# A change to a kernel

A Trainium2 kernel in raw Bass. Each change is traced through the code before it is run; then its result is given, and at the end why.

## The inputs

From the reference program:

~~~python
kernel_name = 'mk_gps_d1_gnn_r8_82fce6'
~~~

The reference program's inputs, by name, type and shape:

~~~text
x: float32 [6250, 256]
src: int32 [106250]
dst: int32 [106250]
edge_attr_16: float32 [106250, 16]
L0_gnn_W1: float32 [256, 256]
L0_gnn_att_src1: float32 [8, 32]
L0_gnn_att_dst1: float32 [8, 32]
L0_gnn_W_e1: float32 [16, 256]
L0_gnn_att_e1: float32 [8, 32]
L0_gnn_b1: float32 [256]
L0_gnn_W2: float32 [256, 256]
L0_gnn_att_src2: float32 [8, 32]
L0_gnn_att_dst2: float32 [8, 32]
L0_gnn_W_e2: float32 [16, 256]
L0_gnn_att_e2: float32 [8, 32]
L0_gnn_b2: float32 [256]
L0_mix_W_qkv: float32 [256, 768]
L0_mix_b_qkv: float32 [768]
L0_mix_W_out: float32 [256, 256]
L0_mix_b_out: float32 [256]
L0_ffn_router_w1: float32 [256, 128]
L0_ffn_router_b1: float32 [128]
L0_ffn_router_w2: float32 [128, 6]
L0_ffn_router_b2: float32 [6]
L0_ffn_expert_w1: float32 [6, 256, 256]
L0_ffn_expert_b1: float32 [6, 256]
L0_ffn_expert_w2: float32 [6, 256, 256]
L0_ffn_expert_b2: float32 [6, 256]
L0_ffn_expert_w3: float32 [6, 256, 256]
L0_ffn_expert_b3: float32 [6, 256]
~~~

## The kernel

This version passes the check below. Parts that the changes do not touch are left out, as marked.

~~~python
from contextlib import ExitStack
import numpy as np
import concourse.bass as bass
from concourse import mybir
F32 = mybir.dt.float32
BF16 = mybir.dt.bfloat16
I32 = mybir.dt.int32
U32 = mybir.dt.uint32
ALU = mybir.AluOpType
ACT = mybir.ActivationFunctionType
AX = mybir.AxisListType
P = 128
N = 6250
E = 106250
F = 256
H = 8
# ... lines 17 to 21 left out
GT = P // H
NG = -(-E // (P * GT))
T = NG * GT
EP = T * P
ROW = F + 2 * H
L = 2 * T
NFIX = -(-T // P)
# ... lines 29 to 33 left out
CH = 2 * P
# ... lines 35 to 39 left out
def clear_semaphores(nc, sems):
# ... lines 41 to 46 left out
def build(nc, x, src_t, dst_t, dst_g, first_row, last_row, edge_b, W1, as1, ad1, We1, ae1, b1, W2, as2, ad2, We2,
          ae2, b2, Wqkv, bqkv, Wout, bout, rw1, rb1, rw2, rb2, ew1, eb1, ew2, eb2, ew3, eb3, out):
    with ExitStack() as top:
        def sb(name, shape, dt=F32, ctx=top):
            return ctx.enter_context(nc.sbuf_tensor(name, shape, dt))
        def pb(name, shape, ctx):
            return ctx.enter_context(nc.psum_tensor(name, shape, F32))
        def sem(name, ctx):
# ... lines 55 to 60 stand in the diff
        same = sb("same", [P, NG, P + 1], BF16)
        ends = sb("ends", [P, NG, 2, 2])
        begins = sb("begins", [P, L + 1], BF16)
        ends_sep = sb("ends_sep", [P, L + 1], BF16)
        ends_same = sb("ends_same", [P, L + 1], BF16)
        parts = sb("parts", [P, T, 2, 2])
        src_sb = sb("src_sb", [P, T + GT], I32)
        rel = sb("rel", [P, T])
# ... lines 69 to 74 stand in the diff
        wedge = sb("wedge", [P, 2, H, H])
        gbias = sb("gbias", [P, 2, 2])
        wq = sb("wq", [P, 2, F])
        bq = sb("bq", [P, F])
        vw = sb("vw", [P, 2, F])
# ... lines 80 to 82 left out
        prepare(nc, sb, pb, sem, locals())
        blocks(nc, sb, pb, sem, locals())
        for layer in range(2):
            edges(nc, sb, pb, sem, locals())
            join(nc, sb, pb, sem, locals())
        node = nc.dram_tensor("node", (NP, MW), F32).ap()
        mid = nc.dram_tensor("mid", (NP, MW), F32).ap()
# ... lines 90 to 95 left out
        front(nc, sb, pb, sem, locals())
        dispatch(nc, sb, pb, sem, locals())
        experts(nc, sb, pb, sem, locals())
def prepare(nc, sb, pb, sem, v):
    ident, sep, same = v["ident"], v["sep"], v["same"]
    begins, ends_sep, ends_same, fix_rows = v["begins"], v["ends_sep"], v["ends_same"], v["fix_rows"]
    src_sb, rel, islast, first_sb = v["src_sb"], v["rel"], v["islast"], v["first_sb"]
    row_iota, hsel = v["row_iota"], v["hsel"]
    wext, wedge, gbias = v["wext"], v["wedge"], v["gbias"]
    wq, bq, vw, bvw, cst = v["wq"], v["bq"], v["vw"], v["bvw"], v["cst"]
    with ExitStack() as ctx:
        def tmp(name, shape, dt=F32):
            return sb(name, shape, dt, ctx)
        dst_sb = tmp("dst_sb", [P, T], I32)
        first_b = tmp("first_b", [P, T], I32)
        last_b = tmp("last_b", [P, T], I32)
        dg = tmp("dg", [P, NG, P], I32)
        pcol = tmp("pcol", [P, 1], I32)
# ... lines 114 to 123 left out
        means = tmp("means", [P, 4])
        wv = tmp("wv", [P, 2, F])
        wvT = tmp("wvT", [P, 2, F])
        wo = tmp("wo", [P, 2, F])
        bv = tmp("bv", [P, 2])
# ... lines 129 to 134 stand in the diff
        s_in = sem("prep_in", ctx)
        s_iota = sem("prep_iota", ctx)
        s_same = sem("prep_same", ctx)
        s_sep = sem("prep_sep", ctx)
        s_ready = sem("prep_ready", ctx)
# ... lines 140 to 146 stand in the diff
            loads.append((to, of))
        load(dst_sb[:], v["dst_t"])
        load(src_sb[:, 0:T], v["src_t"])
        load(first_b[:], v["first_row"].broadcast_to((P, T)))
        load(last_b[:], v["last_row"].broadcast_to((P, T)))
        load(first_sb[:], v["first_row"])
        for b in range(NFIX):
            n = min(P, T - b * P)
            load(fix_rows[0:n, b:b + 1], v["first_row"][:, b * P:b * P + n].rearrange("a p -> p a"))
        for k in range(GT):
            load(dg[H * k:H * k + H], v["dst_g"][:, k, :].unsqueeze(0).broadcast_to((H, NG, P)))
        for l in range(2):
            W, a_s, a_d, W_e, a_e = ((v[f"{n}{l + 1}"]) for n in ("W", "as", "ad", "We", "ae"))
            load(wext[:, :, l, 0:F], W.rearrange("(a p) f -> p a f", p=P))
            for j, a in enumerate((a_s, a_d, a_e)):
                load(att[:, 3 * l + j, :], a.rearrange("(a h) c -> a (h c)", a=1).broadcast_to((P, F)))
# ... lines 163 to 168 left out
        load(bq[:], bqkv[:, 0:F].broadcast_to((P, F)))
        load(wv[:], Wqkv[:, 2 * F:3 * F].rearrange("(a p) f -> p a f", p=P))
        load(wo[:], v["Wout"].rearrange("(a p) f -> p a f", p=P))
        load(bo[:], v["bout"].rearrange("(a f) -> a f", a=1).broadcast_to((P, F)))
        for a in range(2):
            load(bv[:, a:a + 1], v["bqkv"].rearrange("(a p b) -> a p b", p=P, b=1)[4 + a])
        @block.sync
        def _(sp):
            for to, of in loads[0::2]:
                sp.dma_start(to, of).then_inc(s_in, 16)
        @block.scalar
# ... lines 180 to 185 stand in the diff
            nc.gpsimd.iota(irow[:], pattern=[[1, P]], base=0, channel_multiplier=0).then_inc(s_iota, 1)
            nc.gpsimd.iota(ihead[:].rearrange("p a (h c) -> p a h c", c=C), pattern=[[4, 2], [1, 4], [0, C]],
                           base=0, channel_multiplier=0).then_inc(s_iota, 1)
            nc.gpsimd.memset(cst[:, 0:1], -0.5)
            nc.gpsimd.memset(cst[:, 1:2], 0.5)
            nc.gpsimd.memset(cst[:, 2:4], 0.0)
            nc.gpsimd.memset(ones[:], 1.0).then_inc(s_iota, 1)
            pool.wait_ge(s_same, 1)
            nc.gpsimd.tensor_scalar(sep[:], same[:], BIG, -BIG, ALU.mult, ALU.add).then_inc(s_sep, 1)
        @block.vector
        def _(vec):
            vec.wait_ge(s_iota, 4)
            nc.vector.tensor_single_scalar(bits[:, 0:1], pcol[:], 3, ALU.logical_shift_right)
# ... lines 199 to 204 stand in the diff
            nc.vector.tensor_copy(bitsf[:, 0:3], bits[:])
            vec.drain()
            nc.vector.tensor_scalar(ident[:], row_iota[:], bitsf[:, 3:4], None, ALU.is_equal)
            nc.vector.tensor_scalar(bmask[:], row_iota[:, 0:H], bitsf[:, 2:3], None, ALU.is_equal)
            nc.vector.tensor_scalar(hsel[:], headf[:], bitsf[:, 1:2], None, ALU.is_equal)
            vec.wait_ge(s_in, 16 * len(loads))
            nc.vector.tensor_tensor(rel[:], dst_sb[:], first_b[:], ALU.subtract)
            nc.vector.tensor_tensor(islast[:], dst_sb[:], last_b[:], ALU.is_equal)
            nc.vector.memset(src_sb[:, T:T + GT], 0)
# ... lines 214 to 219 left out
            nc.vector.tensor_tensor(begins[:, 2:L:2], first_b[:, 1:T], last_b[:, 0:T - 1], ALU.not_equal)
            nc.vector.tensor_tensor(same[:, :, 1:P], dg[:, :, 1:P], dg[:, :, 0:P - 1], ALU.is_equal).then_inc(s_same, 1)
# ... lines 222 to 224 left out
            for l in range(2):
                for j, to in ((0, wext[:, :, l, F:F + H]), (1, wext[:, :, l, F + H:ROW])):
                    nc.vector.tensor_tensor(prod[:], wext[:, :, l, 0:F],
                                            att[:, 3 * l + j, :].unsqueeze(1).broadcast_to((P, 2, F)), ALU.mult)
# ... lines 229 to 235 left out
                nc.vector.tensor_tensor(wedge[:, l], we_h[:, l, :].unsqueeze(1).broadcast_to((P, H, H)),
                                        bmask[:].unsqueeze(2).broadcast_to((P, H, H)), ALU.mult)
# ... lines 238 to 247 left out
            nc.vector.memset(means[:, 3:4], 0.0).then_inc(s_ready, 1)
            vec.wait_ge(s_t, 1)
            nc.vector.tensor_copy(wvT[:], tp[:].rearrange("p (b f) -> p b f", b=2)).then_inc(s_tc, 1)
            vec.wait_ge(s_mm, 1)
            nc.vector.tensor_copy(vw[:], mm0[:].rearrange("p (b f) -> p b f", b=2))
            nc.vector.tensor_tensor(bvw[:], mm1[:, 0:F], bo[:], ALU.add)
        @block.tensor
        def _(pe):
            pe.wait_ge(s_ready, 1)
            for b in range(2):
# ... lines 258 to 263 stand in the diff
                    nc.tensor.matmul(mm0[:, a * F:a * F + F], wvT[:, b, a * P:a * P + P], wo[:, b, :],
                                     start=(b == 0), stop=(b == 1))
            for b in range(2):
                last = nc.tensor.matmul(mm1[:, 0:F], bvb[:, b, :], wo[:, b, :], start=(b == 0), stop=(b == 1))
            last.then_inc(s_mm, 1)
def blocks(nc, sb, pb, sem, v):
    ident, wext, cst = v["ident"], v["wext"], v["cst"]
    vw, kvw, x = v["vw"], v["kvw"], v["x"]
    table = v["table"][0]
    with ExitStack() as ctx:
        def tmp(name, shape, dt=F32):
            return sb(name, shape, dt, ctx)
# ... lines 276 to 303 left out
        turn = pb("turn", [P, 512], ctx)
        ps_row = [pb(f"ps_row{b}", [P, 512], ctx) for b in range(2)]
        ps_k = pb("ps_k", [P, 512], ctx)
        ps_kx = [pb(f"ps_kx{a}", [P, 512], ctx) for a in range(2)]
        ps_end = pb("ps_end", [P, 512], ctx)
        names = ("w_in", "x0", "x1", "mv", "rstd", "xn", "turned", "copied", "rectified", "row", "rowc", "k", "kc", "k2", "k2r",
                 "kx", "out0", "out1", "setup", "fin", "fins", "finp", "mask")
        s = {n: sem("blk_" + n, ctx) for n in names}
        ctx.callback(clear_semaphores, nc, list(s.values()))
        block = ctx.enter_context(nc.Block())
        def run(eng, step):
            for n in range(5):
                step(n, n % 4, n // 2)
            with eng.Fori(1, NCH // 4 - 1) as i:
                for k in range(1, 5):
                    step(4 * i + k, k % 4, 2 * i + k // 2)
            for n in range(NCH - 4, NCH):
                step(n, n % 4, n // 2, more=n < NCH - 1)
        @block.sync
        def _(sp):
            sp.dma_start(wk[:], v["Wqkv"][:, F:2 * F].rearrange("(a p) f -> p a f", p=P)).then_inc(s["w_in"], 16)
            sp.dma_start(bk[:], v["bqkv"].rearrange("(a f) -> a f", a=1)[:, F:2 * F].broadcast_to((P, F))).then_inc(s["w_in"], 16)
# ... lines 326 to 328 left out
            def fetch(n, q):
                sp.wait_ge(s["xn"], n + 1)
                sp.dma_start(xb[:, q], x[bass.ds(n * CH, CH), :].rearrange("(b p) f -> p b f", p=P)).then_inc(s[f"x{q}"], 16)
# ... lines 332 to 336 left out
        def _(pool):
            nc.gpsimd.iota(inode[:], pattern=[[P, NB]], base=0, channel_multiplier=1).then_inc(s["mask"], 1)
            with pool.Fori(0, NCH) as n:
                pool.wait_ge(s["mv"], n + 1)
                nc.gpsimd.tensor_tensor(rstd[:], epsb[:], cst[:, 0:1].broadcast_to((P, 2)), ALU.pow).then_inc(s["rstd"], 1)
            pool.wait_ge(s["fin"], 1)
            nc.gpsimd.tensor_tensor(inv[:], norm[:], cst[:, 1:2].broadcast_to((P, 2)), ALU.pow).then_inc(s["finp"], 1)
        @block.vector
        def _(vec):
# ... lines 346 to 378 left out
            def centre(n):
                vec.wait_ge(s["k"], n + 1)
                nc.vector.tensor_tensor(kc[:], ps_k[:].rearrange("p (b f) -> p b f", b=2),
                                        bk[:].unsqueeze(1).broadcast_to((P, 2, F)), ALU.add).then_inc(s["kc"], 1)
            def keys(n, q):
# ... lines 384 to 388 left out
                nc.vector.tensor_tensor(inv[:], inv[:], nmask[:, bass.ds(2 * n, 2)], ALU.mult)
# ... lines 390 to 395 left out
            def step(n, u, h, more=True):
                q = u % 2
                if more:
                    moments(1 - q, h + q)
                centre(n)
                if more:
                    normalise(n + 1, (u + 1) % 4)
                keys(n, q)
            moments(0, 0)
            normalise(0, 0)
            run(vec, step)
# ... lines 407 to 428 left out
        def _(act):
            def copy(n):
# ... lines 431 to 433 left out
                nc.scalar.activation(xnT[:], turn[:].rearrange("p (a n) -> p a n", a=2), ACT.Copy).then_inc(s["copied"], 1)
# ... lines 435 to 443 left out
            def rows(n, q, h):
# ... lines 445 to 447 left out
                for b in range(2):
                    op = nc.scalar.activation(row[:, q, b, :], ps_row[b][:, 0:ROW], ACT.Copy)
                op.then_inc(s["rowc"], 1)
                act.wait_ge(s["rowc"], n + 1)
                act.dma_start(table[bass.ds(n * CH, CH), :].rearrange("(b p) f -> p b f", p=P), row[:, q]
                              ).then_inc(s[f"out{q}"], 16)
            def step(n, u, h, more=True):
                squares(n)
                if more:
                    copy(n + 1)
                rows(n, u % 2, h)
                if more:
                    rectify(n + 1)
# ... lines 461 to 463 left out
            run(act, step)
# ... lines 465 to 467 left out
        def _(pe):
            def turns(n, u):
# ... lines 470 to 472 left out
                for a in range(2):
                    for b in range(2):
                        op = nc.tensor.transpose(turn[:, a * CH + b * P:a * CH + b * P + P], xn[:, u, b, a * P:a * P + P], ident[:])
# ... lines 476 to 503 left out
            def step(n, u, h, more=True):
                key_products(n)
                if not isinstance(n, int) or n > 0:
                    sums(n - 1, (u + 3) % 4, first=isinstance(n, int) and n == 1)
                if more:
                    turns(n + 1, (u + 1) % 4)
                row_products(n)
# ... lines 511 to 514 left out
            run(pe, step)
# ... lines 516 to 518 left out
            for b in range(2):
                for a in range(2):
                    nc.tensor.transpose(ps_end[:, b * F + a * P:b * F + a * P + P], kxs[:, a, b * P:b * P + P], ident[:])
            for a in range(2):
                nc.tensor.transpose(ps_k[0:1, a * P:a * P + P], kxs[:, a, F:F + 1], ident[:])
# ... lines 524 to 533 left out
def edges(nc, sb, pb, sem, v):
    layer = v["layer"]
    ident, acc, sep, same, ends = v["ident"], v["acc"], v["sep"], v["same"], v["ends"]
    parts, src_sb, rel, islast = v["parts"], v["src_sb"], v["rel"], v["islast"]
    first_sb, row_iota, wedge = v["first_sb"], v["row_iota"], v["wedge"]
    table = v["table"][layer]
    with ExitStack() as ctx:
        def tmp(name, shape, dt=F32):
            return sb(f"e{layer}_{name}", shape, dt, ctx)
        idx = tmp("idx", [P, 2, GT], I32)
        rows = [tmp(f"rows{q}", [P, GT, ROW]) for q in range(2)]
        win = tmp("win", [P, 2, GT, H])
# ... lines 546 to 551 stand in the diff
        peak = tmp("peak", [P, P])
        seg = tmp("seg", [P, P])
        less = tmp("less", [P, P])
        tot = tmp("tot", [P, P])
        prob = tmp("prob", [P, P])
# ... lines 557 to 566 stand in the diff
        ctx.callback(clear_semaphores, nc, [*s.values(), s_on])
        block = ctx.enter_context(nc.Block())
        def plain(eng):
            eng.wait_ge(s_on, 1)
        @block.sync
        def _(sp):
            first = [sp.alloc_register(f"e{layer}_sp{k}") for k in range(GT)]
            def fetch(g, q):
                sp.wait_ge(s["scores"], g + 1)
                plain(sp)
                sp.reg_load(first, first_sb[0:1, bass.ds(g * GT, GT)])
                for k in range(GT):
# ... lines 579 to 584 stand in the diff
        @block.gpsimd
        def _(pool):
            pool.sem_inc(s_on, 1)
            def gather(g, q):
                pool.wait_ge(s["idx"], g + 1)
                for k in range(GT):
                    pool.wait_ge(s["msg"], 16 * g + k + 1)
                    pool.nop(nofuse=True)
                    nc.gpsimd.indirect_dma_start(
                        out=rows[q][:, k, :], out_offset=None, in_=table,
                        in_offset=bass.IndirectOffsetOnAxis(ap=idx[:, q, k:k + 1], axis=0)).then_inc(s[f"rows{q}"], 16)
            with pool.Fori(0, NG // 2) as i:
                for q in range(2):
# ... lines 598 to 612 stand in the diff
                vec.wait_ge(s["sum"], 16 * g + 16 + k - 3)
                nc.vector.tensor_tensor(
                    msg[:, k % 4, :].rearrange("p (h c) -> p h c", c=C),
                    rows[q][:, k, 0:F].rearrange("p (h c) -> p h c", c=C),
                    ps_pr[q][:, H * k:H * k + H].unsqueeze(2).broadcast_to((P, H, C)), ALU.mult).then_inc(s["msg"], 1)
            def indices(g, q):
                nc.vector.tensor_copy(idx[:, q, :], src_sb[:, bass.ds(g * GT, GT)]).then_inc(s["idx"], 1)
            def leaky(g, q, i, more=True):
# ... lines 621 to 623 left out
                vec.wait_ge(s["scores"], g + 3)
# ... lines 625 to 629 left out
            def highest(g):
                nc.vector.tensor_copy(sepg[:], sep[:, bass.ds(g, 1), :].rearrange("p a b -> p (a b)"))
# ... lines 632 to 635 left out
            def less_highest(g):
# ... lines 637 to 639 left out
                nc.vector.tensor_copy(ends[:, bass.ds(g, 1), :, 0:1].rearrange("p a b c -> p (a b c)"), seg[:, 0:P:P - 1])
            def running(g, q):
                vec.wait_ge(s["ex"], g + 2)
                nc.vector.tensor_tensor_scan(run[q], same[:, bass.ds(g, 1), 0:P].rearrange("p a b -> p (a b)"), ex[q],
                                             0.0, ALU.mult, ALU.add)
                vec.drain()
            def whole(g, q):
                nc.vector.tensor_tensor_scan(tot[:, ::-1], sepg[:, 1:P + 1][:, ::-1], run[q][:, ::-1], -BIG, ALU.add, ALU.max)
                vec.drain()
                nc.vector.tensor_copy(ends[:, bass.ds(g, 1), :, 1:2].rearrange("p a b c -> p (a b c)"), tot[:, 0:P:P - 1])
                nc.vector.tensor_single_scalar(run[q], tot[:], 1e-16, ALU.add)
                vec.drain()
            def inverse(q):
                nc.vector.reciprocal(seg[:], run[q])
                vec.drain()
            def probability(g, q):
                if not isinstance(g, int) or g > 0:
                    vec.wait_ge(s["probT"], g)
                nc.vector.tensor_tensor(prob[:], ex[q], seg[:], ALU.mult).then_inc(s["prob"], 1)
            def step(g, q, i, softmax=True, ahead=True):
                n, p = g + 1, 1 - q
# ... lines 661 to 669 stand in the diff
                        highest(n)
# ... lines 671 to 677 stand in the diff
                        whole(n, p)
                    if softmax and k == 12:
                        inverse(p)
# ... lines 681 to 698 stand in the diff
            running(0, 0)
            whole(0, 0)
            inverse(0)
            probability(0, 0)
            with vec.Fori(0, NG // 2 - 1) as i:
                step(2 * i, 0, i)
                step(2 * i + 1, 1, i)
            step(NG - 2, 0, NG // 2 - 1, ahead=False)
            step(NG - 1, 1, NG // 2 - 1, softmax=False, ahead=False)
# ... lines 708 to 716 stand in the diff
            def window(g, k, at):
                act.wait_ge(s["window"], 16 * g + k + 1)
                act.wait_ge(s["sum"], 16 * g + 16 + k + 1)
                plain(act)
# ... lines 721 to 757 stand in the diff
                        pe.wait_ge(s["less"], g)
                    pe.wait_ge(s[f"win{q}"], 256 * i + 256)
                    pe.wait_ge(s[f"eattr{q}"], 16 * i + 16)
                    for a in range(2):
# ... lines 762 to 774 stand in the diff
            def turn_prob(g, q):
                pe.wait_ge(s["prob"], g + 1)
                nc.tensor.transpose(ps_pr[q][:, 0:P], prob[:], ident[:]).then_inc(s["probT"], 1)
            def total(g, q, k):
                pe.wait_ge(s["msg"], 16 * g + 32 + k + 1)
                pe.wait_ge(s["taken"], 16 * g + k + 1)
                for a in range(2):
                    op = nc.tensor.matmul(ps_sum[k % 4][:, a, 0:WIN], msg[:, k % 4, a * P:a * P + P], hot[:, q, k, :],
                                          start=(a == 0), stop=True, skip_group_check=True)
                op.then_inc(s["sum"], 1)
            def step(g, q, i, softmax=True, ahead=True):
# ... lines 786 to 806 stand in the diff
            ahead_of_all(0, 4)
            turn_alpha(0)
            turn_prob(0, 0)
            ahead_of_all(1, 3)
            with pe.Fori(0, NG // 2 - 1) as i:
                step(2 * i, 0, i)
                step(2 * i + 1, 1, i)
            step(NG - 2, 0, NG // 2 - 1, ahead=False)
            step(NG - 1, 1, NG // 2 - 1, softmax=False, ahead=False)
def join(nc, sb, pb, sem, v):
    layer, acc, ends, parts = v["layer"], v["acc"], v["ends"], v["parts"]
    ident, hsel, wext, gbias, fix_rows = v["ident"], v["hsel"], v["wext"], v["gbias"], v["fix_rows"]
    begins, sep, same = v["begins"], v["ends_sep"], v["ends_same"]
    result = v["table"][1] if layer == 0 else v["conv"]
    WIDTH = ROW if layer == 0 else F
    FUNC = ACT.Relu if layer == 0 else ACT.Identity
    Q = L // 4
    with ExitStack() as ctx:
        def tmp(name, shape, dt=F32):
            return sb(f"j{layer}_{name}", shape, dt, ctx)
# ... lines 827 to 830 left out
        ex, weight = fwd, mx
        inv = tmp("inv", [H, T])
        a = tmp("a", [P, L])
        b = tmp("b", [P, L])
        total = tmp("total", [P, 2, T])
        hT = tmp("hT", [P, 2, 2, CH])
        fixT = tmp("fixT", [P, 2, T])
        row = tmp("row", [P, 2, 2, WIDTH])
        fix = tmp("fix", [P, NFIX, WIDTH])
        ps = [pb(f"j{layer}_{q}", [P, 512], ctx) for q in range(4)]
        ps_row = [[pb(f"j{layer}_row{q}{k}", [P, 512], ctx) for k in range(2)] for q in range(2)]
        names = ("pick", "picked", "less", "ex", "weight", "inv", "spread", "taken", "total", "hT", "row", "rowc",
                 "out0", "out1", "fixT", "fix", "fixc", "put", "on")
        s = {n: sem(f"j{layer}_{n}", ctx) for n in names}
# ... lines 845 to 847 left out
        def _(sp):
            def store(n, q):
                sp.wait_ge(s["rowc"], n + 3)
                sp.dma_start(result[bass.ds(n * CH, CH), :].rearrange("(b p) f -> p b f", p=P), row[:, q]
# ... lines 852 to 857 left out
        def _(pool):
            pool.wait_ge(s["out0"], 16 * (HALF + 1))
            pool.wait_ge(s["out1"], 16 * HALF)
            for f in range(NFIX):
                n = min(P, T - f * P)
                pool.wait_ge(s["fixc"], f + 1)
                nc.gpsimd.indirect_dma_start(
                    out=result, out_offset=bass.IndirectOffsetOnAxis(ap=fix_rows[0:n, f:f + 1], axis=0),
                    in_=fix[0:n, f, :], in_offset=None).then_inc(s["put"], 16)
            pool.wait_ge(s["put"], 16 * NFIX)
        @block.tensor
        def _(pe):
            def pick(what, f):
# ... lines 871 to 873 left out
                for k in range(4):
                    m = H * (4 * f + k)
                    op = nc.tensor.matmul(ps[f][0:H, 2 * NG * k:2 * NG * k + 2 * NG], ident[:, m:m + H], ends[:, :, :, what],
                                          start=True, stop=True, skip_group_check=True)
                op.then_inc(s["pick"], 1)
            def spread(of, half, f, bank):
                nc.tensor.matmul(ps[bank][:, 0:Q], hsel[0:H, half, :], of[:, f * Q:f * Q + Q], start=True, stop=True
                                 ).then_inc(s["spread"], 1)
            def project(n, q):
                pe.wait_ge(s["hT"], n + 1)
                pe.wait_ge(s["rowc"], n + 1)
                for k in range(2):
                    for h in range(2):
                        if layer == 0:
                            op = nc.tensor.matmul(ps_row[q][k][:, 0:ROW], hT[:, q, h, k * P:k * P + P], wext[:, h, 1, :],
                                                  start=(h == 0), stop=(h == 1))
                        else:
                            op = nc.tensor.transpose(ps_row[q][k][:, h * P:h * P + P], hT[:, q, h, k * P:k * P + P], ident[:])
# ... lines 892 to 917 left out
            for f in range(NFIX):
                n = min(P, T - f * P)
# ... lines 920 to 925 left out
                for h in range(2):
                    if layer == 0:
                        op = nc.tensor.matmul(ps_row[slot][k][0:n, 0:ROW], fixT[:, h, f * P:f * P + n], wext[:, h, 1, :],
                                              start=(h == 0), stop=(h == 1))
                    else:
                        op = nc.tensor.transpose(ps_row[slot][k][0:n, h * P:h * P + P], fixT[:, h, f * P:f * P + n], ident[:])
                op.then_inc(s["fix"], 1)
        @block.scalar
        def _(act):
            def entries(t):
                return t.rearrange("p (g f k e) -> p f k g e", g=NG, f=4, k=4)
            def picked(what, f):
                act.wait_ge(s["pick"], 4 * what + f + 1)
                nc.scalar.activation(entries((mx, sm)[what][:])[:, f],
                                     ps[f][0:H, 0:Q].rearrange("p (k g e) -> p k g e", k=4, e=2), ACT.Copy
                                     ).then_inc(s["picked"], 1)
            def biased(n, q):
                act.wait_ge(s["row"], n + 1)
                act.wait_ge(s["on"], 1)
                for h in range(2):
                    op = nc.scalar.activation(hT[:, q, h, :], acc[:, h, bass.ds(n * CH, CH)], FUNC,
                                              bias=gbias[:, layer, h:h + 1])
                op.then_inc(s["hT"], 1)
            def rows(n, q, i):
# ... lines 950 to 952 left out
                for k in range(2):
                    op = nc.scalar.activation(row[:, q, k, :], ps_row[q][k][:, 0:WIDTH], ACT.Copy)
# ... lines 955 to 968 left out
            nc.scalar.activation(ex[:], top[:], ACT.Exp).then_inc(s["ex"], 1)
# ... lines 970 to 972 left out
            for h in range(2):
                act.wait_ge(s["total"], h + 1)
                op = nc.scalar.activation(fixT[:, h, :], total[:, h, :], FUNC, bias=gbias[:, layer, h:h + 1])
            op.then_inc(s["fixT"], 1)
            for f in range(NFIX):
                n = min(P, T - f * P)
                slot, k = divmod(f % 4, 2)
                act.wait_ge(s["fix"], f + 1)
                nc.scalar.activation(fix[0:n, f, :], ps_row[slot][k][0:n, 0:WIDTH], ACT.Copy).then_inc(s["fixc"], 1)
        @block.vector
        def _(vec):
# ... lines 984 to 990 left out
            vec.wait_ge(s["ex"], 1)
            nc.vector.tensor_tensor(weight[:], ex[:], sm[:], ALU.mult)
# ... lines 993 to 1002 left out
            for half in range(2):
                for f in range(4):
                    vec.wait_ge(s["spread"], 4 * half + f + 1)
                    nc.vector.tensor_tensor(
                        a[:, f * Q:f * Q + Q].rearrange("p (t e) -> p t e", e=2),
                        ps[f][:, 0:Q].rearrange("p (t e) -> p t e", e=2),
# ... lines 1009 to 1018 left out
            for half in range(2):
                for f in range(2):
                    vec.wait_ge(s["spread"], 8 + 2 * half + f + 1)
                    op = nc.vector.tensor_tensor(total[:, half, f * Q:f * Q + Q], total[:, half, f * Q:f * Q + Q],
                                                 ps[2 * half + f][:, 0:Q], ALU.mult)
                op.then_inc(s["total"], 1)
def run_chunks(eng, step):
    for n in range(-2, 5):
        step(n, 0, n)
    with eng.Fori(1, NCH // 4 - 1) as i:
        for k in range(1, 5):
            step(4 * i + k, i, k)
    for n in range(NCH - 4, NCH + 2):
        step(n, 0, n)
def there(n):
    return not isinstance(n, int) or 0 <= n < NCH
def front(nc, sb, pb, sem, v):
    ident, cst, wq, bq, vw, bvw, kvw = (v[k] for k in ("ident", "cst", "wq", "bq", "vw", "bvw", "kvw"))
    logits, x, conv, node = (v[k] for k in ("logits", "x", "conv", "node"))
    ew, eb, eb3 = v["ew"], v["eb"], v["eb3b"]
    with ExitStack() as ctx:
        def tmp(name, shape, dt=F32):
            return sb("f_" + name, shape, dt, ctx)
# ... lines 1042 to 1061 left out
        ps_x, ps_q2, ps_y, ps_q, ps_m, ps_r = (pb("f_ps_" + n, [P, 512], ctx) for n in ("x", "q2", "y", "q", "m", "r"))
# ... lines 1063 to 1065 left out
        s = {n: sem("f_" + n, ctx) for n in names}
# ... lines 1067 to 1072 left out
        later += [(eb3[:], v["eb3"].rearrange("(a e) f -> a e f", a=1).broadcast_to((P, NEXP, F)))]
        small = [(rw1[:], v["rw1"].rearrange("(a p) f -> p a f", p=P)),
                 (rb1[:], v["rb1"].rearrange("(p b) -> p b", b=1)), (rw2[:], v["rw2"]),
                 (rb2[:], v["rb2"].rearrange("(a f) -> a f", a=1).broadcast_to((P, NEXP)))]
# ... lines 1077 to 1080 left out
        def _(sp):
            def step(n, i, k):
                if isinstance(n, int) and 0 <= n < 5:
                    for to, of in later[n::5]:
                        sp.dma_start(to, of).then_inc(s["w_in"], 16)
                if there(n + 2):
                    q, at = (k + 2) % 2, (n + 2) * CH
                    sp.wait_ge(s["base"], n + 3)
                    sp.dma_start(xb[:, q], x[bass.ds(at, CH), :].rearrange("(b p) f -> p b f", p=P)).then_inc(s[f"x{q}"], 16)
                    sp.dma_start(cb[:, q], conv[bass.ds(at, CH), :].rearrange("(b p) f -> p b f", p=P)).then_inc(s[f"c{q}"], 16)
                if there(n - 1):
                    sp.wait_ge(s["x2"], n)
                    sp.dma_start(node[bass.ds((n - 1) * CH, CH), 0:F].rearrange("(b p) f -> p b f", p=P), x2[:, (k - 1) % 4]
                                 ).then_inc(s[f"x2{(k - 1) % 4}"], 16)
                    sp.wait_ge(s["yn"], n)
                    sp.dma_start(node[bass.ds((n - 1) * CH, CH), F:2 * F].rearrange("(b p) f -> p b f", p=P), yn[:, (k - 1) % 2]
                                 ).then_inc(s[f"y{(k - 1) % 2}"], 16)
# ... lines 1098 to 1105 left out
        def _(pool):
            def step(n, i, k):
                m, q, u = n + 2, (k + 2) % 2, (k + 2) % 4
                if there(m):
                    pool.wait_ge(s["eps"], m + 1)
                    nc.gpsimd.tensor_tensor(rstd[:, 0], eps[:, 0], cst[:, 0:1].broadcast_to((P, 2)), ALU.pow).then_inc(s["rstd"], 1)
                if there(n + 1):
                    pool.wait_ge(s["qss"], n + 2)
                    nc.gpsimd.tensor_tensor(qs[:, 4:6], qs[:, 2:4], cst[:, 1:2].broadcast_to((P, 2)), ALU.pow).then_inc(s["qsr"], 1)
                if there(m):
                    pool.wait_ge(s["xn"], m + 1)
                    if not isinstance(m, int):
                        pool.wait_ge(s[f"x2{u}"], 16 * (i + (k + 2) // 4))
                    elif m >= 4:
                        pool.wait_ge(s[f"x2{u}"], 16 * (m // 4))
                    nc.gpsimd.tensor_tensor(x2[:, u], xb[:, q], xn[:], ALU.add)
                    pool.drain()
                    pool.wait_ge(s[f"c{q}"], 16 * (2 * i + (k + 2) // 2) + 16)
                    nc.gpsimd.tensor_tensor(x2[:, u], x2[:, u], cb[:, q], ALU.add)
                    pool.drain()
                    nc.gpsimd.tensor_tensor(x2[:, u], x2[:, u], bvw[:].unsqueeze(1).broadcast_to((P, 2, F)), ALU.add
                                            ).then_inc(s["base"], 1)
                if there(n):
                    pool.wait_ge(s["eps2"], n + 1)
                    nc.gpsimd.tensor_tensor(rstd[:, 1], eps[:, 1], cst[:, 0:1].broadcast_to((P, 2)), ALU.pow).then_inc(s["rstd2"], 1)
            run_chunks(pool, step)
        @block.vector
        def _(vec):
# ... lines 1134 to 1146 left out
            def step(n, i, k):
# ... lines 1148 to 1153 left out
                if there(n + 1):
                    vec.wait_ge(s["q"], n + 2)
                    nc.vector.tensor_tensor(qc[:], ps_q[:].rearrange("p (b f) -> p b f", b=2),
                                            bq[:].unsqueeze(1).broadcast_to((P, 2, F)), ALU.add).then_inc(s["qc"], 1)
                if there(n - 2):
                    vec.wait_ge(s["lg"], n - 1)
                    nc.vector.tensor_tensor(logits[:, bass.ds(2 * n - 4, 2), :],
                                            ps_r[:, CH:CH + 2 * NEXP].rearrange("p (b e) -> p b e", b=2),
                                            rb2[:].unsqueeze(1).broadcast_to((P, 2, NEXP)), ALU.add).then_inc(s["lgc"], 1)
# ... lines 1163 to 1200 left out
        def _(act):
            def turned(ps, to, wait, at, done):
                act.wait_ge(s[wait], at)
                nc.scalar.activation(to, ps[:].rearrange("p (a m) -> p a m", a=2), ACT.Copy).then_inc(s[done], 1)
            def step(n, i, k):
                if there(n):
                    turned(ps_q2, q2T[:], "qt", n + 1, "qtc")
                if there(n + 1):
                    act.wait_ge(s["qc"], n + 2)
                    if there(n):
                        act.wait_ge(s["qt"], n + 1)
                    for b in range(2):
                        nc.scalar.activation(q2[:, b, :], qc[:, b, :], ACT.Square, accum_out=qs[:, b:b + 1])
                    act.drain()
                    for b in range(2):
                        op = nc.scalar.activation(q4[:, b, :], q2[:, b, :], ACT.Square, accum_out=qs[:, 2 + b:3 + b])
                    op.then_inc(s["qss"], 1)
                if there(n + 2):
                    if there(n):
                        act.wait_ge(s["mix"], n + 1)
                    turned(ps_x, xnT[:, k % 2], "xt", n + 4, "xtc")
                if there(n - 1):
                    turned(ps_y, yT[:], "yt", n, "ytc")
                    act.wait_ge(s["rh"], n)
                    nc.scalar.activation(rhT[:], ps_r[:, 0:CH], ACT.Relu, bias=rb1[:]).then_inc(s["rhc"], 1)
# ... lines 1226 to 1230 left out
        def _(pe):
# ... lines 1232 to 1236 left out
            def step(n, i, k):
# ... lines 1238 to 1289 left out
def dispatch(nc, sb, pb, sem, v):
    row_iota, logits, node = v["row_iota"], v["logits"], v["node"]
    who, owner = v["who"], v["owner"]
    RING = 3
    NQ = -(-NR // 4)
    with ExitStack() as ctx:
        def tmp(name, shape, dt=F32):
            return sb("d_" + name, shape, dt, ctx)
# ... lines 1298 to 1307 left out
        pcol = tmp("pcol", [P, 1], I32)
        pcolf = tmp("pcolf", [P, 2])
# ... lines 1310 to 1335 left out
        s_iota, s_less, s_ex, s_gap, s_e, s_sel, s_ps, s_hot, s_scaled, s_used, s_who, s_weight, s_stored = (
            sem("d_" + n, ctx) for n in ("iota", "less", "ex", "gap", "e", "sel", "ps", "hot", "scaled", "used", "who",
# ... lines 1338 to 1342 left out
        def _(sp):
            sp.wait_ge(s_weight, 1)
            sp.dma_start(node.rearrange("(b p) f -> p b f", p=P)[:, :, 2 * F:MW], weight[:]).then_inc(s_stored, 16)
            sp.wait_ge(s_stored, 16)
        @block.gpsimd
        def _(pool):
            nc.gpsimd.iota(pcol[:], pattern=[[0, 1]], base=0, channel_multiplier=1).then_inc(s_iota, 1)
            nc.gpsimd.iota(nodei[:], pattern=[[P, NB]], base=1, channel_multiplier=1).then_inc(s_iota, 1)
            nc.gpsimd.iota(it[:], pattern=[[TH, 2], [1, TH]], base=0, channel_multiplier=0).then_inc(s_iota, 1)
# ... lines 1352 to 1382 left out
        def _(vec):
# ... lines 1384 to 1402 left out
            vec.wait_ge(s_iota, 3)
# ... lines 1404 to 1479 left out
            for c in range(NQ):
                n, q, at = of_chunk(c), c % RING, 4 * c
# ... lines 1482 to 1487 left out
                nc.vector.tensor_tensor(
                    lane[:, q, 0:2 * n, :], row_iota[:].unsqueeze(1).broadcast_to((P, 2 * n, P)),
                    halff[:, 0, at:at + n, :].rearrange("p b j -> p (b j)").unsqueeze(2).broadcast_to((P, 2 * n, P)),
                    ALU.is_equal).then_inc(s_hot, 1)
# ... lines 1492 to 1507 left out
def experts(nc, sb, pb, sem, v):
    ident, node, mid, out = v["ident"], v["node"], v["mid"], v["out"]
# ... lines 1510 to 1513 left out
    with ExitStack() as ctx:
        def tmp(name, shape, dt=F32):
            return sb("x_" + name, shape, dt, ctx)
# ... lines 1517 to 1529 left out
        s = {n: sem("x_" + n, ctx) for n in names}
# ... lines 1531 to 1538 left out
        def _(pool):
            nc.gpsimd.memset(z[:, 0, :], 0.0).then_inc(s["on"], 1)
            def fetch(t, of):
# ... lines 1542 to 1544 left out
                nc.gpsimd.indirect_dma_start(
                    out=y[:, u, :], out_offset=None, in_=of,
                    in_offset=bass.IndirectOffsetOnAxis(ap=who[:, t:t + 1], axis=0)).then_inc(s[f"y{u}"], 16)
            def fetch_sums(t):
                nc.gpsimd.indirect_dma_start(
                    out=z[:, t - TH, :], out_offset=None, in_=mid,
                    in_offset=bass.IndirectOffsetOnAxis(ap=who[:, t:t + 1], axis=0)).then_inc(s["z"], 16)
# ... lines 1552 to 1601 left out
        def _(vec):
            regs = [vec.alloc_register(f"x_vec{k}") for k in range(RY + 2)]
            def weights(k, e):
                nc.vector.tensor_copy(w[:, k % 2].rearrange("p m a f -> p m (a f)"),
                                      ew[:, 0:2, bass.ds(e, 1)].rearrange("p m e a f -> p m (e a f)")).then_inc(s["w"], 1)
# ... lines 1607 to 1716 left out
        for to, of in (("W", "W"), ("as", "att_src"), ("ad", "att_dst"), ("We", "W_e"), ("ae", "att_e"), ("b", "b")):
            arrays[to + l] = w["L0_gnn_" + of + l]
    for to, of in (("Wqkv", "W_qkv"), ("bqkv", "b_qkv"), ("Wout", "W_out"), ("bout", "b_out")):
        arrays[to] = w["L0_mix_" + of]
    for to, of in (("r", "router"), ("e", "expert")):
        for part in ("w1", "b1", "w2", "b2") + (("w3", "b3") if to == "e" else ()):
# ... lines 1723 to 1733 left out
~~~

## The check

Each version is built for the chip and then run in the instruction-level simulator with its race detector on. The run must end, and the outputs must be finite and agree with the reference within bounds. A version can fail by a data race, a semaphore race, a deadlock, NaN or inf, wrong values, a read of memory that it has not written, or a refusal by the build. The simulator fills memory that was never written with NaN and refuses most reads of bytes that still belong to an earlier tile.

## Change 1, to the kernel above

~~~diff
--- before.py
+++ after.py
@@ -55,6 +55,7 @@
             return ctx.enter_context(nc.semaphore(name))
         table = [nc.dram_tensor(f"table{l}", (NP, ROW), F32).ap() for l in range(2)]
         conv = nc.dram_tensor("conv", (NP, F), F32).ap()
+        rel_rows = nc.dram_tensor("rel_rows", (T, P), F32).ap()
         ident = sb("ident", [P, P])
         acc = sb("acc", [P, 2, NP])
         sep = sb("sep", [P, NG, P + 1], BF16)
@@ -69,6 +70,7 @@
         islast = sb("islast", [P, T])
         first_sb = sb("first_sb", [1, T], I32)
         row_iota = sb("row_iota", [P, P])
+        pcolf = sb("pcolf", [P, 1])
         fix_rows = sb("fix_rows", [P, NFIX], I32)
         hsel = sb("hsel", [P, 2, P])
         wext = sb("wext", [P, 2, 2, ROW])
@@ -129,6 +131,8 @@
         bvb = tmp("bvb", [P, 2, P])
         ones = tmp("ones", [P, P])
         bo = tmp("bo", [P, F])
+        relT = tmp("relT", [P, NFIX, P])
+        rt = [pb(f"prep_r{b}", [P, 512], ctx) for b in range(2)]
         tp = pb("prep_t", [P, 512], ctx)
         mm0 = pb("prep_m0", [P, 512], ctx)
         mm1 = pb("prep_m1", [P, 512], ctx)
@@ -140,7 +144,9 @@
         s_t = sem("prep_transposed", ctx)
         s_tc = sem("prep_copied", ctx)
         s_mm = sem("prep_product", ctx)
-        ctx.callback(clear_semaphores, nc, [s_in, s_iota, s_same, s_sep, s_ready, s_t, s_tc, s_mm])
+        s_rel = sem("prep_rel", ctx)
+        s_stored = sem("prep_stored", ctx)
+        ctx.callback(clear_semaphores, nc, [s_in, s_iota, s_same, s_sep, s_ready, s_t, s_tc, s_mm, s_rel, s_stored])
         block = ctx.enter_context(nc.Block())
         loads = []
         def load(to, of):
@@ -180,6 +186,16 @@
         def _(act):
             for to, of in loads[1::2]:
                 act.dma_start(to, of).then_inc(s_in, 16)
+            for b in range(2):
+                act.wait_ge(s_rel, b + 1)
+                n = min(4, NFIX - 4 * b)
+                nc.scalar.activation(relT[:, 4 * b:4 * b + n, :], rt[b][:, 0:n * P].rearrange("p (b e) -> p b e", b=n), ACT.Copy
+                                     ).then_inc(s_rel, 1)
+            act.wait_ge(s_rel, 4)
+            full = T // P
+            act.dma_start(v["rel_rows"][0:full * P, :].rearrange("(b p) e -> p b e", p=P), relT[:, 0:full, :]).then_inc(s_stored, 16)
+            act.dma_start(v["rel_rows"][full * P:T, :], relT[0:T - full * P, full, :]).then_inc(s_stored, 16)
+            act.wait_ge(s_stored, 32)
         @block.gpsimd
         def _(pool):
             nc.gpsimd.iota(pcol[:], pattern=[[0, 1]], base=0, channel_multiplier=1).then_inc(s_iota, 1)
@@ -199,6 +215,7 @@
             nc.vector.tensor_single_scalar(bits[:, 1:2], pcol[:], 7, ALU.bitwise_and)
             nc.vector.tensor_single_scalar(bits[:, 2:3], pcol[:], 4, ALU.logical_shift_right)
             nc.vector.tensor_copy(bitsf[:, 3:4], pcol[:])
+            nc.vector.tensor_copy(v["pcolf"][:], pcol[:])
             nc.vector.tensor_copy(row_iota[:], irow[:])
             nc.vector.tensor_copy(headf[:], ihead[:])
             vec.drain()
@@ -258,6 +275,11 @@
                 for a in range(2):
                     last = nc.tensor.transpose(tp[:, b * F + a * P:b * F + a * P + P], wv[:, a, b * P:b * P + P], ident[:])
             last.then_inc(s_t, 1)
+            for b in range(NFIX):
+                n = min(P, T - b * P)
+                last = nc.tensor.transpose(rt[b // 4][0:n, b % 4 * P:b % 4 * P + P], rel[:, b * P:b * P + n], ident[:])
+                if b % 4 == 3 or b == NFIX - 1:
+                    last.then_inc(s_rel, 1)
             pe.wait_ge(s_tc, 1)
             for a in range(2):
                 for b in range(2):
@@ -546,6 +568,7 @@
         eattr = tmp("eattr", [P, 2, 2, P])
         hot = tmp("hot", [P, 2, GT, WIN])
         hotT = tmp("hotT", [P, 4, P])
+        relb = tmp("relb", [P, 2, GT, P])
         sepg = tmp("sepg", [P, P + 1], BF16)
         al = tmp("al", [P, P])
         lr = tmp("lr", [P, P])
@@ -557,10 +580,11 @@
         msg = tmp("msg", [P, 4, F])
         ps_al = pb(f"e{layer}_ps_al", [P, 512], ctx)
         ps_pr = [pb(f"e{layer}_ps_pr{q}", [P, 512], ctx) for q in range(2)]
-        ps_hot = pb(f"e{layer}_ps_hot", [P, 512], ctx)
-        ex, run, iota = ([ps[:, P * c:P * c + P] for ps in ps_pr] for c in (1, 2, 3))
+        const = pb(f"e{layer}_const", [P, 512], ctx)
+        ex, run = ([ps[:, P * c:P * c + P] for ps in ps_pr] for c in (1, 2))
+        iota, pcol = const[:, 0:P], const[:, P:P + 1]
         ps_sum = [pb(f"e{layer}_ps_sum{q}", [P, 2, F], ctx) for q in range(4)]
-        names = ("idx", "rows0", "rows1", "win0", "win1", "eattr0", "eattr1", "hot", "hotT", "hotTc",
+        names = ("idx", "rows0", "rows1", "win0", "win1", "eattr0", "eattr1", "rel0", "rel1", "hotT", "part",
                  "scores", "leaky", "turned", "less", "ex", "prob", "probT", "msg", "sum", "window", "taken")
         s = {n: sem(f"e{layer}_{n}", ctx) for n in names}
         s_on = sem(f"e{layer}_on", ctx)
@@ -579,6 +603,8 @@
                     at = sp.snap(first[k], min_val=0, max_val=N)
                     sp.dma_start(win[:, q, k, :], table[bass.ds(at, P), F + H:ROW]).then_inc(s[f"win{q}"], 16)
                 sp.dma_start(eattr[:, q], v["edge_b"][:, bass.ds(g * 2, 2), :]).then_inc(s[f"eattr{q}"], 16)
+                sp.dma_start(relb[:, q], v["rel_rows"][bass.ds(g * GT, GT), :].unsqueeze(0).broadcast_to((P, GT, P))
+                             ).then_inc(s[f"rel{q}"], 16)
             with sp.Fori(0, NG // 2) as i:
                 for q in range(2):
                     fetch(2 * i + q, q)
@@ -598,15 +624,22 @@
                     gather(2 * i + q, q)
         @block.vector
         def _(vec):
-            def one_hots(g, q, r, at):
+            def one_hots(g, q, r, i):
                 if not isinstance(g, int) or g > 1:
                     vec.wait_ge(s["sum"], 16 * g + 4 * r - 12)
+                if r == 0:
+                    vec.wait_ge(s[f"rel{q}"], 16 * i + 16)
                 plain(vec)
-                nc.vector.tensor_copy(hot[:, q, 4 * r:4 * r + 4, P:P + 1],
-                                      islast[:, bass.ds(g * GT + 4 * r, 4)].unsqueeze(2))
-                nc.vector.tensor_tensor(hot[:, q, 4 * r:4 * r + 4, 0:P], iota[at].unsqueeze(1).broadcast_to((P, 4, P)),
-                                        rel[:, bass.ds(g * GT + 4 * r, 4)].unsqueeze(2).broadcast_to((P, 4, P)),
-                                        ALU.is_equal).then_inc(s["hot"], 1)
+                if r == 3:
+                    nc.vector.tensor_copy(hot[:, q, :, P:P + 1], islast[:, bass.ds(g * GT, GT)].unsqueeze(2))
+                nc.vector.tensor_tensor(hot[:, q, 4 * r:4 * r + 4, 0:P], iota.unsqueeze(1).broadcast_to((P, 4, P)),
+                                        rel[:, bass.ds(g * GT + 4 * r, 4)].unsqueeze(2).broadcast_to((P, 4, P)), ALU.is_equal)
+                if r == 0:
+                    vec.wait_ge(s["scores"], g + 2)
+                else:
+                    vec.wait_ge(s["part"], 3 * g + r)
+                nc.vector.tensor_tensor(hotT[:], relb[:, q, 4 * r:4 * r + 4, :], pcol.unsqueeze(2).broadcast_to((P, 4, P)),
+                                        ALU.is_equal).then_inc(s["hotT"], 1)
             def message(g, q, k):
                 if k == 0:
                     vec.wait_ge(s["probT"], g + 1)
@@ -661,9 +694,9 @@
                 for k in range(GT):
                     message(g, q, k)
                     if softmax and k == 1:
-                        one_hots(n, p, 3, q)
+                        one_hots(n, p, 3, None)
                     if ahead and k == 5:
-                        one_hots(g + 2, q, 0, q)
+                        one_hots(g + 2, q, 0, i + 1)
                     if softmax and k == 6:
                         leaky(n, p, i if p == 1 else i + 1, more=ahead)
                     if softmax and k == 7:
@@ -671,7 +704,7 @@
                     if softmax and k == 8:
                         less_highest(n)
                     if ahead and k == 9:
-                        one_hots(g + 2, q, 1, q)
+                        one_hots(g + 2, q, 1, i + 1)
                     if softmax and k == 10:
                         running(n, p)
                     if softmax and k == 11:
@@ -681,18 +714,18 @@
                     if softmax and k == 13:
                         probability(n, p)
                     if ahead and k == 14:
-                        one_hots(g + 2, q, 2, q)
+                        one_hots(g + 2, q, 2, i + 1)
             vec.sem_inc(s["msg"], 32)
             vec.wait_ge(s_on, 1)
-            for q in range(2):
-                nc.vector.tensor_copy(iota[q], row_iota[:])
+            nc.vector.tensor_copy(iota, row_iota[:])
+            nc.vector.tensor_copy(pcol, v["pcolf"][:])
             vec.drain()
             indices(0, 0)
             indices(1, 1)
             for r in range(4):
                 one_hots(0, 0, r, 0)
             for r in range(3):
-                one_hots(1, 1, r, 1)
+                one_hots(1, 1, r, 0)
             leaky(0, 0, 0)
             highest(0)
             less_highest(0)
@@ -708,9 +741,6 @@
         @block.scalar
         def _(act):
             first = [act.alloc_register(f"e{layer}_act{k}") for k in range(GT)]
-            def hot_copy(g, r):
-                act.wait_ge(s["hotT"], 4 * g + r + 1)
-                nc.scalar.activation(hotT[:], ps_hot[:].rearrange("p (k e) -> p k e", k=4), ACT.Copy).then_inc(s["hotTc"], 1)
             def exps(g, q):
                 act.wait_ge(s["less"], g + 1)
                 nc.scalar.activation(ex[q], less[:], ACT.Exp).then_inc(s["ex"], 1)
@@ -721,37 +751,24 @@
                 nc.scalar.activation(acc[:, :, bass.ds(at[k], P)], ps_sum[k % 4][:, :, 0:P], ACT.Copy).then_inc(s["window"], 1)
                 nc.scalar.activation(parts[:, bass.ds(g * GT + k, 1)].rearrange("p t a b -> p (t a) b"),
                                      ps_sum[k % 4][:, :, 0:P + 1:P], ACT.Copy).then_inc(s["taken"], 1)
-            def step(g, q, softmax=True, ahead=True):
+            def step(g, q, softmax=True):
                 act.reg_load(first, first_sb[0:1, bass.ds(g * GT, GT)])
                 at = [act.snap(first[k], min_val=0, max_val=N) for k in range(GT)]
                 for k in range(GT):
                     window(g, k, at)
-                    if softmax and k == 1:
-                        hot_copy(g + 1, 3)
                     if softmax and k == 8:
                         exps(g + 1, 1 - q)
-                    if ahead and k in (5, 9, 14):
-                        hot_copy(g + 2, {5: 0, 9: 1, 14: 2}[k])
             act.sem_inc(s["window"], 1)
             act.sem_inc(s["taken"], 4)
             act.sem_inc(s["ex"], 1)
-            for r in range(4):
-                hot_copy(0, r)
             exps(0, 0)
-            for r in range(3):
-                hot_copy(1, r)
             with act.Fori(0, NG // 2 - 1) as i:
                 step(2 * i, 0)
                 step(2 * i + 1, 1)
-            step(NG - 2, 0, ahead=False)
-            step(NG - 1, 1, softmax=False, ahead=False)
+            step(NG - 2, 0)
+            step(NG - 1, 1, softmax=False)
         @block.tensor
         def _(pe):
-            def turn_hot(g, q, r):
-                pe.wait_ge(s["hot"], 4 * g + r + 1)
-                for k in range(4):
-                    op = nc.tensor.transpose(ps_hot[:, k * P:k * P + P], hot[:, q, 4 * r + k, 0:P], ident[:])
-                op.then_inc(s["hotT"], 1)
             def scores(g, q, r, i):
                 if r == 0:
                     if not isinstance(g, int) or g > 0:
@@ -762,13 +779,12 @@
                         nc.tensor.matmul(ps_al[:, 64 * a:64 * a + 64], eattr[:, q, a, :],
                                          wedge[:, layer].rearrange("p b h -> p (b h)"), start=(a == 0), stop=False,
                                          skip_group_check=True)
-                pe.wait_ge(s["hotTc"], 4 * g + r + 1)
+                pe.wait_ge(s["hotT"], 4 * g + r + 1)
                 for k in range(4):
                     m = H * (4 * r + k)
                     op = nc.tensor.matmul(ps_al[:, m:m + H], hotT[:, k, :], win[:, q, 4 * r + k, :], start=False,
                                           stop=(r == 3 and k == 3), skip_group_check=True)
-                if r == 3:
-                    op.then_inc(s["scores"], 1)
+                op.then_inc(s["scores" if r == 3 else "part"], 1)
             def turn_alpha(g):
                 pe.wait_ge(s["leaky"], g + 1)
                 nc.tensor.transpose(ps_al[:, P:2 * P], lr[:], ident[:]).then_inc(s["turned"], 1)
@@ -786,21 +802,16 @@
                 n, p, m, j = g + 1, 1 - q, g + 2, i + 1
                 for k in range(GT):
                     total(g, q, k)
-                    if softmax and k == 1:
-                        turn_hot(n, p, 3)
                     if softmax and k == 2:
                         scores(n, p, 3, None)
                     if softmax and k == 6:
                         turn_alpha(n)
                     if ahead and k in (9, 10, 15):
                         scores(m, q, {9: 0, 10: 1, 15: 2}[k], j)
-                    if ahead and k in (5, 9, 14):
-                        turn_hot(m, q, {5: 0, 9: 1, 14: 2}[k])
                     if softmax and k == 13:
                         turn_prob(n, p)
             def ahead_of_all(g, rounds):
                 for r in range(rounds):
-                    turn_hot(g, g, r)
                     scores(g, g, r, 0)
             pe.sem_inc(s["sum"], 16)
             pe.sem_inc(s["scores"], 2)
~~~

### Trace

1. Hunks in order.
 - `rel_rows` DRAM `(T, P)`; `pcolf` `[P,1]`.
 - Prepare: tile `relT` `[P,NFIX,P]`, PSUM `rt[0..1]`, semaphores `s_rel`, `s_stored` (both added to the clear list).
 - ACT block: two copies `rt[b]` to `relT`, two stores to `rel_rows`.
 - DVE: copy of `pcol` into `pcolf`. PE: `NFIX` transposes of `rel` into `rt`.
 - Edges: `relb` `[P,2,GT,P]`; `ps_hot` becomes `const`; `iota` and `pcol` live there; semaphores `hot`, `hotTc` go, `rel0`, `rel1`, `part` come.
 - SP: a broadcast load of `rel_rows` into `relb`.
 - `one_hots` now builds `hot` and `hotT`; its fourth argument becomes `i`.
 - ACT `hot_copy` and PE `turn_hot` are removed; `scores` waits on `hotT` and increments `part` or `scores`.

2. Numbers. `GT = 16`, `NG = ceil(106250/2048) = 52`, `T = 832`, `NFIX = 7`, `full = 6`, `T - full*P = 64`. The stores cover rows 0 to 767 and 768 to 831, which is all of `rel_rows`.

3. PE transposes. For b = 0..5, n = 128; for b = 6, n = 64. `rt[b // 4]` gives bank 0 for b = 0..3 and bank 1 for b = 4..6. The increment `last.then_inc(s_rel, 1)` fires at b = 3 and b = 6, so PE adds 1 twice. Sources: `rel` and `ident` are written by DVE well before `s_ready`, for which PE waits. Shapes: input `[128, n]`, output `[n, 128]`, fp32 into PSUM; legal.

4. ACT reads. Question: does each copy wait for its own bank? The lines are `act.wait_ge(s_rel, b + 1)` and, after the copy, `.then_inc(s_rel, 1)` on the same `s_rel`.
 - b = 0: wait for 1. Only PE's first increment can supply it, since ACT has added nothing. Bank 0 is complete, because matmuls complete in program order.
 - The copy of bank 0 then adds 1 from ACT. With PE's first increment the value is now 2, whether or not PE has reached b = 6.
 - b = 1: wait for 2. Either PE's second increment or ACT's own first one meets it. In the second case nothing has shown that the transposes of b = 4, 5 and 6 are done.
 
 The wait therefore proves nothing about bank 1. On a schedule where PE is held between b = 3 and b = 6, ACT reads `rt[1]` while PE writes it. PE usually runs far ahead of a 512-column copy, but no line orders it so. The later `act.wait_ge(s_rel, 4)` needs all four increments and is sound, though it comes after the read. This wait can be met by different increments: a fault.

5. The extent of the second copy. `n = min(4, 7 - 4) = 3`, so it reads `rt[1][:, 0:384]` on all 128 partitions. b = 6 wrote `rt[1][0:64, 256:384]` only. Question: who writes partitions 64 to 127 of columns 256 to 383? No printed line does, and prepare is the first user of PSUM here. The Trainium skill's PSUM page says that only the columns and partitions named get data. So the copy takes 64 partitions of never-written words into `relT[64:128, 6, :]`. The store uses only `relT[0:64, 6, :]`, so that data never leaves. Still, it is a read of unwritten memory, at the copy that follows the faulty wait.

6. The stores and their readers. `act.wait_ge(s_rel, 4)` covers both copies and `act.wait_ge(s_stored, 32)` both DMAs, each landing in full. Edges runs in a later block. Closed.

7. `pcolf`. It is written by DVE from `pcol` after `s_iota`, and read in edges, a later block, by `tensor_copy(pcol, v["pcolf"][:])`, with a `vec.drain()` before use. fp32 into PSUM from DVE is legal. The two `tensor_tensor` instructions of `one_hots` take one PSUM input each (`iota` or `pcol`) and one SBUF input (`rel` or `relb`); legal. Only DVE touches bank `const`, so no collision.

8. PSUM banks in edges: `ps_al` 1, `ps_pr` 2, `const` 1, `ps_sum` 4 (2 KiB each) make 8, as before. Prepare: 2 + 3 = 5. Closed.

9. SBUF in edges. Printed or readily sized persistent tiles: `acc` about 51200 B (if `NP` is 6400), `sep` and `same` 26832, three begin/end masks 9990, `parts` 13312, index and flag tiles about 13376, weights and the rest about 16000; near 130.6 KB. Edge tiles: `rows` 34816, `hot` 16512 (if `WIN` is 129), `relb` 16384, `msg` 4096, the rest about 9000; near 81 KB. The sum is about 211.5 KB against about 208 KiB. It is tight, but several shapes stand in left-out lines, so no refusal follows from what is printed.

10. `relb` reuse. `fetch(g, q)` waits `scores >= g + 1`; PE starts it at 2, so for g = 2 it needs 3, that is scores of g = 0 done. Those wait for `hotT` of round 3, which follows the last read of `relb[:, 0]` for g = 0. Arrival: `one_hots(g + 2, q, 0, i + 1)` waits `rel` for 16(i+1) + 16; trip i = 0 needs 32, the second load of the slot. The opening calls use i = 0 and need 16. Closed for first and middle trips; the last, i = 24, needs 16·26 = 416, which is the 26th load of the slot.

11. `hotT` reuse. Round 0 of g waits `scores >= g + 2`: group g − 1 round 3 done. Round r waits `part >= 3g + r`: for g = 2, r = 1 that is 7, meaning 3 + 3 + 1 increments. PE's consumer waits `hotT >= 4g + r + 1`. Opening: DVE round 0 of g = 0 wants scores 2, which `sem_inc` gives. No cycle: PE's opening rounds (4 and 3) match DVE's.

12. Removed `hot` waits. `total` reads `hot` after `msg` of the same group, a DVE increment that comes after every `one_hots` of that group on the in-order queue, and past `hotT` that PE has already waited for. Closed.

13. Weighing. The edges rewrite holds. Prepare's ACT block has two faults: the wait for 2 on `s_rel`, which PE's and ACT's own increments can both meet, and the copy over unwritten partitions of `rt[1]`. The wait is met first in the program and is there on every schedule as an ambiguous count; the bank 1 data race is its consequence, and the unwritten read comes at the next instruction. The forecast is a semaphore race, with the unwritten read next in line.

Verdict before the run: it fails with a semaphore race (chance of passing: 4 in 100).

### Result

The version read memory that it had not written, or went out of bounds.

~~~text
RuntimeError: Attempt to read data for psum tensor prep_r1 (id: 2) accessed memory that's partially uninitialized
~~~

## Trying a fix

Step 5 found it: `prep_r1` is `rt[1]`, whose 384-column copy includes 64 unwritten partitions. Each block must be copied over its own `n` partitions. The shared `s_rel` of step 4 and, against step 11, an opening wait cycle on `part` are mended as well.

~~~diff
--- before.py
+++ after.py
@@ -147,5 +147,6 @@
         s_rel = sem("prep_rel", ctx)
         s_stored = sem("prep_stored", ctx)
-        ctx.callback(clear_semaphores, nc, [s_in, s_iota, s_same, s_sep, s_ready, s_t, s_tc, s_mm, s_rel, s_stored])
+        s_relc = sem("prep_rel_copied", ctx)
+        ctx.callback(clear_semaphores, nc, [s_in, s_iota, s_same, s_sep, s_ready, s_t, s_tc, s_mm, s_rel, s_stored, s_relc])
         block = ctx.enter_context(nc.Block())
         loads = []
@@ -187,10 +188,10 @@
             for to, of in loads[1::2]:
                 act.dma_start(to, of).then_inc(s_in, 16)
-            for b in range(2):
-                act.wait_ge(s_rel, b + 1)
-                n = min(4, NFIX - 4 * b)
-                nc.scalar.activation(relT[:, 4 * b:4 * b + n, :], rt[b][:, 0:n * P].rearrange("p (b e) -> p b e", b=n), ACT.Copy
-                                     ).then_inc(s_rel, 1)
-            act.wait_ge(s_rel, 4)
+            for b in range(NFIX):
+                act.wait_ge(s_rel, b // 4 + 1)
+                n = min(P, T - b * P)
+                nc.scalar.activation(relT[0:n, b, :], rt[b // 4][0:n, b % 4 * P:b % 4 * P + P], ACT.Copy
+                                     ).then_inc(s_relc, 1)
+            act.wait_ge(s_relc, NFIX)
             full = T // P
             act.dma_start(v["rel_rows"][0:full * P, :].rearrange("(b p) e -> p b e", p=P), relT[:, 0:full, :]).then_inc(s_stored, 16)
@@ -725,6 +726,4 @@
             for r in range(4):
                 one_hots(0, 0, r, 0)
-            for r in range(3):
-                one_hots(1, 1, r, 0)
             leaky(0, 0, 0)
             highest(0)
@@ -734,4 +733,6 @@
             inverse(0)
             probability(0, 0)
+            for r in range(3):
+                one_hots(1, 1, r, 0)
             with vec.Fori(0, NG // 2 - 1) as i:
                 step(2 * i, 0, i)
~~~

All seven copies read only transposed words, and `s_rel` now counts PE alone. In the opening, `one_hots(1, 1, 1, 0)` waits for `part` 4, which PE supplies only after `turn_alpha(0)` and `turn_prob(0, 0)`; moving group 1 behind `probability(0, 0)` breaks that cycle. Its round 3 still finds `part` at 6. The remaining risk is an order in left-out lines, such as `leaky`, or a race hidden so far; a pass is likely. Chance of passing: 83 in 100.

The patched version passed the check.

The pass confirms that the seven copies and the new opening order hold together in the simulator; the patched version was not run on a chip. No run tested the `s_relc` or the `one_hots` hunk alone. The patch cures the over-read. Of group 1's opening rounds, 1 and 2 had to move behind `probability(0, 0)`, for which PE's `turn_prob(0, 0)` waits. Of PE's counts, round 0 needs only `scores >= 3`, which group 0 supplies, so moving it adds more order than needed.

## Why change 1 failed

The rule that decides comes from the check: a copy out of PSUM that takes in words never written is refused, even where no later instruction uses the surplus. Before the change, `rel` did not pass through PSUM, so no copy of it took in a partial last block.

For this read only the checker objects, since the store takes rows 0 to 63 of the last block. The unordered wait on `s_rel` beside it is a different matter: a chip could read the second bank too early (not run).

A second rule follows from the printed code: two in-order queues hang when each waits for an increment that the other issues only later. Before the change, DVE's opening `one_hots` calls waited only for `s_on`, so that cycle could not arise.

The trace in hindsight. Step 5 found the read, but step 13 put it behind the `s_rel` wait of step 4. That wait is a real fault, since ACT's own increment can make 2. The over-read, which this run reported, occurs on every schedule. The patched version removes the wait fault: ACT counts its copies on `s_relc`.

Step 11 is false in "No cycle". DVE's `one_hots(1, 1, 1, 0)` waits `part >= 4`, while group 0 leaves 3. PE gives the fourth in `ahead_of_all(1, 3)`, after `turn_alpha(0)`, which waits `leaky >= 1`. DVE issues `leaky(0, 0, 0)` only after the opening loop for group 1, so the two queues would hang, on a chip too (not run). Matching the round counts was taken as proof without following PE's order. Step 13's "The edges rewrite holds" is therefore false too. The patched version moves that loop after `probability(0, 0)`.

To carry over. When a partial last tile is written to PSUM and evacuated together with full ones, compare the partitions of the copy with those of the last write. When a new wait is added to a prologue, walk both queues in program order, not only their counts.
